# A change to a kernel

A Trainium2 kernel in raw Bass. Each change is traced through the code before it is run; then its result is given, and at the end why.

## The inputs

From the reference program:

~~~python
kernel_name = 'mk_dlrm_tower_d1_rec_r8_5430c8'
~~~

The reference program's inputs, by name, type and shape:

~~~text
dense_ctx: float32 [512, 16]
ids: int32 [512, 39]
tbl_0: float32 [1250, 16]
tbl_1: float32 [1250, 16]
tbl_2: float32 [1000, 16]
tbl_3: float32 [12500, 16]
tbl_4: float32 [125000, 16]
tbl_5: float32 [1250, 16]
tbl_6: float32 [1000, 16]
tbl_7: float32 [12500, 16]
tbl_8: float32 [12500, 16]
tbl_9: float32 [125000, 16]
tbl_10: float32 [125000, 16]
tbl_11: float32 [125000, 16]
tbl_12: float32 [12500, 16]
tbl_13: float32 [125000, 16]
tbl_14: float32 [1250, 16]
tbl_15: float32 [1250, 16]
tbl_16: float32 [1000, 16]
tbl_17: float32 [125000, 16]
tbl_18: float32 [1000, 16]
tbl_19: float32 [1250, 16]
tbl_20: float32 [12500, 16]
tbl_21: float32 [125000, 16]
tbl_22: float32 [1000, 16]
tbl_23: float32 [125000, 16]
tbl_24: float32 [1000, 16]
tbl_25: float32 [12500, 16]
tbl_26: float32 [1000, 16]
tbl_27: float32 [1000, 16]
tbl_28: float32 [12500, 16]
tbl_29: float32 [1250, 16]
tbl_30: float32 [1250, 16]
tbl_31: float32 [125000, 16]
tbl_32: float32 [1000, 16]
tbl_33: float32 [1000, 16]
tbl_34: float32 [1250, 16]
tbl_35: float32 [1250, 16]
tbl_36: float32 [1000, 16]
tbl_37: float32 [1250, 16]
tbl_38: float32 [1250, 16]
W_top1: float32 [400, 512]
b_top1: float32 [512]
W_top2: float32 [512, 256]
b_top2: float32 [256]
W_top3: float32 [256, 1]
L0_rec_W0: float32 [128, 1521]
L0_rec_b0: float32 [128]
L0_rec_W1: float32 [128, 4992]
L0_rec_b1: float32 [128]
L0_rec_W2: float32 [128, 4992]
L0_rec_b2: float32 [128]
~~~

## The kernel

This version passes the check below. Parts that the changes do not touch are left out, as marked.

~~~python
import concourse.bass as bass
from concourse import mybir
from contextlib import ExitStack
import numpy as np
F32 = mybir.dt.float32
F32R = mybir.dt.float32r
I32 = mybir.dt.int32
ALU = mybir.AluOpType
ACT = mybir.ActivationFunctionType
AX = mybir.AxisListType
VOCAB = [1250, 1250, 1000, 12500, 125000, 1250, 1000, 12500, 12500, 125000, 125000, 125000, 12500,
         125000, 1250, 1250, 1000, 125000, 1000, 1250, 12500, 125000, 1000, 125000, 1000, 12500, 1000,
         1000, 12500, 1250, 1250, 125000, 1000, 1000, 1250, 1250, 1000, 1250, 1250]
B, NF, D, H = 512, 39, 16, 128
CTX = 16
T1, T2 = 512, 256
P = 128
TB = P // D
TG = 4
GB = TB * TG
NG = B // GB
GC = GB * D
NJ = 40
NQ, QF = 4, 10
NSH = 3
NCH = 7
PP = NF * NSH
XROWS = 2 * NF - 20
XBASE = [17 - NSH * c for c in range(NCH - 1)] + [0]
SHIFTS = [[19 - base - r for r in range(NSH)] for base in XBASE]
NB = 7
# ... lines 32 to 93 stand in the diff
    return count(g, each // 2, each if par == 0 else each // 2)
def build(nc, table, ids, first_row, ident_in, w0a, w0b, w1, w2, b0, b1, b2,
          wt1, wt1c, bt1, wt2, bt2, wt3, ctx_t, xt, out):
    es = ExitStack()
    with es:
        def sb(name, shape, dt=F32):
            return es.enter_context(nc.sbuf_tensor(name, shape, dt))
        def pb(name):
            return es.enter_context(nc.psum_tensor(name, [P, 512], F32))
        def sem(name):
            return es.enter_context(nc.semaphore(name))
        w_hi = sb("w_hi", [P, NA * H], F32R)
        w_lo = sb("w_lo", [P, NA * H], F32R)
        w1b = sb("w1b", [P, NB, H])
# ... lines 108 to 117 stand in the diff
        acc = sb("acc", [P, 2, 512])
        x2 = sb("x2", [P, TG, H])
        rows = sb("rows", [P, 2, QF, D])
        emb_t = sb("emb_t", [P, 2, GC])
# ... lines 122 to 136 stand in the diff
        s_w0 = sem("s_w0")
        s_w1 = sem("s_w1")
        s_w1hi = sem("s_w1hi")
        s_w1lo = sem("s_w1lo")
        s_idx = sem("s_idx")
        s_rows = [sem("s_rows0"), sem("s_rows1")]
# ... lines 143 to 151 stand in the diff
        s_l0 = sem("s_l0")
        s_x1hi = sem("s_x1hi")
        s_x1f = sem("s_x1f")
        s_x1 = sem("s_x1")
        s_unit = sem("s_unit")
        s_embs = sem("s_embs")
        s_embd = sem("s_embd")
        s_y = sem("s_y")
        s_yb = sem("s_yb")
        s_scaled = sem("s_scaled")
        s_chain = sem("s_chain")
        s_outer = sem("s_outer")
        s_outer_sb = sem("s_outer_sb")
# ... lines 165 to 171 left out
        s_z = sem("s_z")
# ... lines 173 to 179 left out
        s_ysb = sem("s_ysb")
        s_out = sem("s_out")
# ... lines 182 to 190 stand in the diff
        w0b_raw = outer_flat[:, NA * H + NCH * H:NA * H + 2 * NCH * H]
        w0s_f = w0s[:, :, :].rearrange("p c h -> p (c h)")
        b0_c, b2_c, b0x, b2x = (bias[:, i:i + 1] for i in range(4))
        w2_hi_flat = x1_hi[:, :, :].rearrange("p a n -> p (a n)")
        w2_lo_flat = x1_lo[:, :, :].rearrange("p a n -> p (a n)")
        w2_hi = w2_hi_flat.rearrange("p (c h) -> p c h", c=8)
# ... lines 197 to 212 stand in the diff
            sp.dma_start(ids_sb[:, :], ids).then_inc(s_ids, 16)
            sp.dma_start(first_sb[:, :], first_row).then_inc(s_ids, 16)
            sp.dma_start(ident[:, :], ident_in).then_inc(s_const, 16)
            sp.dma_start(bias[:, 0:1], b0).then_inc(s_const, 16)
            sp.dma_start(bias[:, 1:2], b2).then_inc(s_const, 16)
# ... lines 218 to 224 stand in the diff
            sp.dma_start(w1b[:, :, :].rearrange("p c h -> p (c h)"), w1[:, 0:NB * H]).then_inc(s_const, 16)
            def spread(g, par):
                def to(q, base, n):
# ... lines 228 to 231 left out
                sp.dma_start(to(2, 0, QF), rows[2 * GB:3 * GB, par, :, :]).then_inc(s_xt, 16)
                sp.dma_start(to(3, QF, QF - 1), rows[3 * GB:4 * GB, par, 0:QF - 1, :]).then_inc(s_xt, 16)
# ... lines 234 to 269 stand in the diff
                    diagonal(g + 1, 1 - par)
            sp.wait_ge(s_rows[0], 16 * QF)
            spread(0, 0)
# ... lines 273 to 279 stand in the diff
            fetch(1, 1)
            sp.wait_ge(s_embs, 1)
            diagonal(0, 0)
            body(0, 0)
            with sp.Fori(0, 6) as pair:
                body(pair * 2 + 1, 1)
# ... lines 286 to 297 stand in the diff
            sp.dma_start(wt2_sb, wt2).then_inc(s_top, 16)
            sp.dma_start(ctx_sb[:, :], ctx_t).then_inc(s_top, 16)
            sp.wait_ge(s_ysb, 1)
            sp.dma_start(out, acc[0:1, 0, 0:B]).then_inc(s_out, 16)
# ... lines 302 to 316 stand in the diff
                if kind == "L":
                    pe.wait_ge(s_chain, chained(of, (KIND[a % NS], a // NS, a % NS)))
                elif kind == "B":
                    pe.wait_ge(s_chain, chained(of, ("F", a, 0)))
                elif kind == "E":
# ... lines 322 to 327 stand in the diff
                for t in range(TG):
# ... lines 329 to 349 stand in the diff
            def slot(g, par, s, o):
                t, k = divmod(s, NS)
                if s == 0:
                    pe.wait_ge(s_x1, count(g, 2, 1))
                if isinstance(g, int) and g == 0 and t == 0:
                    pe.wait_ge(s_w1lo, k + 1)
                hi = x1_hi[:, par, t * P:(t + 1) * P]
                lo = x1_lo[:, par, t * P:(t + 1) * P]
                c = slice(k * 512, (k + 1) * 512)
# ... lines 359 to 395 stand in the diff
            with pe.Fori(0, 6) as pair:
                body(pair * 2 + 1, 1)
# ... lines 398 to 433 stand in the diff
                        top1(m, 1, outer[:, NF, :])
                pe.wait_ge(s_w2lo, n + 1)
# ... lines 436 to 444 stand in the diff
            pe.wait_ge(s_z, 2)
            for m in range(4):
                top1(m, 2, x_sum2, stop=True).then_inc(s_h1ps, 1)
# ... lines 448 to 460 stand in the diff
        def _(act):
            def fields_out(g, par, ps):
                act.wait_ge(s_unit, count(g, 1, 1))
                if not (isinstance(g, int) and g < 2):
                    act.wait_ge(s_embd, count(g, 16 * TB, -16 * TB))
                    act.wait_ge(s_scaled, count(g, TG * NV, -TG * NV))
                    act.wait_ge(s_chain, chained(g - 2, ("R", TG - 1, 0)))
                nc.scalar.copy(embs[:, par, :, :].rearrange("p t f -> p (t f)"),
                               ps[:, 0:TG * NJ]).then_inc(s_embs, 1)
            def x1_out(g, par):
                act.wait_ge(s_l0, count(g, NCH, NCH))
                if not (isinstance(g, int) and g < 2):
                    act.wait_ge(s_y, count(g, SG, -SG))
                nc.scalar.activation(x1_hi[:, par, :], ps_x1[:, :], ACT.Identity, bias=b0_c,
                                     scale=1.0).then_inc(s_x1hi, 1)
            def x1_whole(g):
                act.wait_ge(s_x1, count(g, 2, 2))
                if not (isinstance(g, int) and g < 1):
                    act.wait_ge(s_prodb, count(g, NB, 0))
                nc.scalar.activation(x1f[:, :], ps_x1[:, :], ACT.Identity, bias=b0_c,
                                     scale=1.0).then_inc(s_x1f, 1)
# ... lines 482 to 491 stand in the diff
                    c = slice(i * H, (i + 1) * H)
                    last = nc.scalar.mul(ps[:, c], ps[:, c], embs[:, par, t, f + i:f + i + 1])
# ... lines 494 to 510 stand in the diff
            for k in range(NS):
                c = slice(k * 512, (k + 1) * 512)
                nc.scalar.copy(w_hi[:, c], w1_raw[:, c]).then_inc(s_w1hi, 1)
# ... lines 514 to 517 left out
            with act.Fori(0, 6) as pair:
                body(pair * 2 + 1, 1)
                body(pair * 2 + 2, 0)
            for g in range(13, NG):
                if g == NG - 1:
# ... lines 523 to 529 stand in the diff
            for n in range(NF // 3):
# ... lines 531 to 533 left out
                nc.scalar.copy(w2_hi_flat[:, k * H:(k + 2) * H], w2_raw[:, f * H:(f + 2) * H]).then_inc(s_w2hi, 1)
# ... lines 535 to 552 stand in the diff
                dve.wait_ge(s_x1hi, count(g, 1, 1))
                nc.vector.scalar_tensor_tensor(out=x1_lo[:, par, :], in0=ps_x1[:, :], scalar=b0_c,
                                               in1=x1_hi[:, par, :].bitcast(F32), op0=ALU.add,
                                               op1=ALU.subtract).then_inc(s_x1, 1)
                nc.vector.reduce_sum(z0[:, bass.ds(g * GB, GB)],
# ... lines 558 to 576 stand in the diff
                    if prev is not None and prev[0] in "VF" and i == 0:
                        after(g, prev)
                    elif prev is not None and prev[0] == "D":
# ... lines 580 to 607 stand in the diff
                            x1_low(g + 1, 1 - par)
# ... lines 609 to 623 stand in the diff
            for k in range(NS):
                dve.wait_ge(s_w1hi, k + 1)
                c = slice(k * 512, (k + 1) * 512)
# ... lines 627 to 634 stand in the diff
                body(pair * 2 + 1, 1)
# ... lines 636 to 650 stand in the diff
                    dve.wait_ge(s_ohi, 2 * n + i + 1)
                    nc.vector.tensor_tensor(o_lo[k], outer[:, 3 * n + 1 + i, :], o_hi[k].bitcast(F32),
                                            ALU.subtract).then_inc(s_olo, 1)
            for m in (1, 3):
                dve.wait_ge(s_h1ps, m + 1)
# ... lines 656 to 662 stand in the diff
            def gather(g, par, i):
                if i == 0:
                    if not (isinstance(g, int) and g < 2):
                        pool.wait_ge(s_xt, count(g, 96, -96))
                    pool.sem_inc(s_pool_passed)
                    nc.gpsimd.tensor_tensor(idx[:, par, :], ids_sb[:, bass.ds(g * QF, QF)], first_sb[:, :],
                                            ALU.add).then_inc(s_idx, 1)
                    pool.wait_ge(s_idx, count(g, 1, 1))
                    pool.sem_inc(s_pool_passed)
                nc.gpsimd.indirect_dma_start(
# ... lines 673 to 697 stand in the diff
                    gather(g, g % 2, i)
            body(0, 0, POOL_FIRST)
# ... lines 700 to 710 left out
def _layout(inputs):
# ... lines 712 to 716 left out
    first = np.zeros(NJ, np.int32)
# ... lines 718 to 723 left out
    done = set()
# ... lines 725 to 751 left out
def kernel(**inputs):
# ... lines 753 to 756 left out
    for name, a in _layout(inputs):
        a = np.ascontiguousarray(a)
        arrays[f"in_{name}"] = a
        args.append(nc.dram_tensor(f"in_{name}", a.shape, mybir.dt.from_np(a.dtype), kind="ExternalInput").ap())
    res = nc.dram_tensor("out_0", (1, B), F32, kind="ExternalOutput").ap()
    xt = nc.dram_tensor("xt", (XROWS + 1, B * D), F32).ap()
# ... lines 763 to 765 left out
~~~

## The check

Each version is built for the chip and then run in the instruction-level simulator with its race detector on. The run must end, and the outputs must be finite and agree with the reference within bounds. A version can fail by a data race, a semaphore race, a deadlock, NaN or inf, wrong values, a read of memory that it has not written, or a refusal by the build. The simulator fills memory that was never written with NaN and refuses most reads of bytes that still belong to an earlier tile.

## Change 1, to the kernel above

~~~diff
--- before.py
+++ after.py
@@ -32,62 +32,81 @@
 NA = NF - NB
 NS = NA // 4
 SG = TG * NS
-KIND = "DVVVDVVV"
+KIND = "VVDVVVDV"
 NV = KIND.count("V")
 YB = 7
-E_AT, E_ACT = 24.5, 24.5
-M_AT, M_FIRST = [0.6 + 2 * c for c in range(NCH)], [14.6 + 2 * c for c in range(NCH)]
-B_AT = [14, 18, 22, 26]
+TH = TB // 2
+LAG_V = 1.1
 B_PARTS = [(-0.3, range(0, 4)), (1.7, range(4, NB))]
-O_AT, O_ACT = [19.8, 23.8, 29.3, 37.3], [20.7, 24.7, 30.7, 38.7]
-X1_ACT, X1_DVE, X1F_ACT = 14.6, 16, 16.6
-X1_ACT_FIRST, X1_DVE_FIRST, X1F_ACT_FIRST = 28.6, 29.2, 30.6
-LAG_V = 1.1
-FIN_AT = [15, 19, 23, 27]
-def in_a_body(at):
-    return sorted((x % SG, x < SG, what) for x, what in at)
-def chain_order(x1_at):
-    at = [(x1_at, ("X", 0, 0))]
+MIDDLE = dict(m=[0.6 + 4.3 * c for c in range(NCH)], x1=(28.2, 28.8, 30.0), b=[14, 22, 30, 38],
+              f=[15, 23, 31, 39], o=[19.8, 26.8, 35.8, 43.8], e=19.5, n=[7.9, 15.9, 23.9, 31.9])
+FIRST = dict(MIDDLE, m=[14.6 + 2 * c for c in range(NCH)], x1=(28.6, 29.2, 30.6))
+LAST = dict(MIDDLE, b=[14, 18, 22, 26], f=[15, 19, 23, 27], o=[19.8, 24.8, 29.8, 40])
+O_ACT = 1.3
+def chain_order(at):
+    steps = [(at["x1"][1], ("X", 0, 0))]
     for t in range(TG):
         for k in range(NS):
-            at.append((t * NS + k + (LAG_V if KIND[k] == "V" else 0.2), (KIND[k], t, k)))
-        at.append((t * NS + NS - 1 + LAG_V + 0.05, ("R", t, 0)))
-        at.append((FIN_AT[t], ("F", t, 0)))
-    return in_a_body(at)
-CHAIN, CHAIN_FIRST = chain_order(X1_DVE), chain_order(X1_DVE_FIRST)
-CHAIN_AT, done = {}, [0, 0]
-for _, own, what in CHAIN:
-    done[own] += {"D": 4, "X": 0}.get(what[0], 1)
-    CHAIN_AT[what] = (sum(done), done[own], own)
-CHAINS, LATE = sum(done), done[0]
-TILE_CHAIN = [[w for _, _, w in sorted((not own, x, w) for x, own, w in CHAIN if w[0] != "X" and w[1] == t)]
-              for t in range(TG)]
+            steps.append((t * NS + k + (LAG_V if KIND[k] == "V" else 0.2), (KIND[k], t, k)))
+        steps.append((t * NS + NS - 1 + LAG_V + 0.05, ("R", t, 0)))
+        steps.append((at["f"][t], ("F", t, 0)))
+    return steps
+def pe_order(at):
+    steps = [(s, ("L", s, 0)) for s in range(SG)] + [(at["e"], ("E", 0, 0))]
+    steps += [(x, ("N", i, 0)) for i, x in enumerate(at["n"])]
+    steps += [(m, ("M", c, 0)) for c, m in enumerate(at["m"])]
+    steps += [(s + d + 0.01 * i, ("B", t, i)) for t, s in enumerate(at["b"]) for d, part in B_PARTS for i in part]
+    steps += [(s + d, (o, t, 0)) for t, s in enumerate(at["o"]) for o, d in (("O", 0), ("Q", 0.01))]
+    return steps
+def act_order(at):
+    steps = [(t * NS + k, ("V", t, k)) for t in range(TG) for k in range(NS) if KIND[k] == "V"]
+    steps += [(at["e"] + 0.5, ("E", 0, 0)), (at["x1"][0], ("X", 0, 0)), (at["x1"][2], ("Y", 0, 0))]
+    return steps + [(s + O_ACT, ("O", t, 0)) for t, s in enumerate(at["o"])]
+def in_bodies(order):
+    def late(at):
+        return [(x - SG, False, what) for x, what in order(at) if x >= SG]
+    def own(at):
+        return [(x, True, what) for x, what in order(at) if x < SG]
+    def sort(steps):
+        return [(mine, what) for x, mine, what in sorted(steps)]
+    return {"first": sort(own(FIRST) + late(MIDDLE)), "middle": sort(own(MIDDLE) + late(MIDDLE)),
+            "last": sort([(x, True, what) for x, what in order(LAST)] + late(MIDDLE))}
+def body_of(g):
+    return {0: "first", NG - 1: "last"}.get(g, "middle") if isinstance(g, int) else "middle"
+def there(g):
+    return not isinstance(g, int) or 0 <= g < NG
+PE_ORDER, ACT_ORDER, CHAIN = in_bodies(pe_order), in_bodies(act_order), in_bodies(chain_order)
+BANKED = {kind: [(what, own) for own, what in steps if what[0] in "LOQEN" or what[0] == "B" and what[2] == 0]
+          for kind, steps in PE_ORDER.items()}
+assert all(len(BANKED[kind]) % YB == 0 for kind in ("first", "middle"))
+assert [w for w, _ in BANKED["first"]] == [w for w, _ in BANKED["middle"]]
+def late_in_body(what):
+    return (what, False) in BANKED["middle"]
+def bank_number(g, what, own):
+    return BANKED[body_of(g)].index((what, own)) % YB
+def chain_counts(kind):
+    counts, n = {}, 0
+    for own, what in CHAIN[kind]:
+        if kind == "first" and not own:
+            continue
+        n += {"D": 4, "X": 0}.get(what[0], 1)
+        counts[own, what] = n
+    return counts, n
+CHAIN_AT = {kind: chain_counts(kind)[0] for kind in CHAIN}
+CHAINS = chain_counts("middle")[1]
+LATE = CHAINS - chain_counts("first")[1]
+def tile_chain(g, t):
+    own = [what for mine, what in CHAIN[body_of(g)] if mine and what[0] != "X" and what[1] == t]
+    after = [what for mine, what in CHAIN["middle"] if not mine and what[1] == t]
+    return own if body_of(g) == "last" else own + after
 def chained(g, what, before=0):
-    n, alone, own = CHAIN_AT[what]
-    if isinstance(g, int) and own and g == 0:
-        return alone - before
-    if isinstance(g, int) and not own and g == NG - 1:
-        return NG * CHAINS - LATE + alone - before
-    return count(g, CHAINS, n - before - LATE + (0 if own else CHAINS))
-def pe_order(m_at):
-    at = [(s, ("L", s, 0)) for s in range(SG)] + [(E_AT, ("E", 0, 0)), (SG - 0.1, ("N", 0, 0))]
-    at += [(m, ("M", c, 0)) for c, m in enumerate(m_at)]
-    at += [(s + d + 0.01 * i, ("B", t, i)) for t, s in enumerate(B_AT) for d, part in B_PARTS for i in part]
-    at += [(s, ("O", t, 0)) for t, s in enumerate(O_AT)]
-    return in_a_body(at)
-PE_ORDER, PE_FIRST = pe_order(M_AT), pe_order(M_FIRST)
-BANKED = [(what, own) for _, own, what in PE_ORDER if what[0] in "LOEN" or what[0] == "B" and what[2] == 0]
-BANK_AT = {what: i for i, (what, _) in enumerate(BANKED)}
-assert len(BANKED) % YB == 0
-def act_order(x1, x1f):
-    at = [(t * NS + k, ("V", t, k)) for t in range(TG) for k in range(NS) if KIND[k] == "V"]
-    at += [(E_ACT, ("E", 0, 0)), (x1, ("X", 0, 0)), (x1f, ("Y", 0, 0))]
-    at += [(s, ("O", t, 0)) for t, s in enumerate(O_ACT)]
-    return in_a_body(at)
-ACT_ORDER, ACT_FIRST = act_order(X1_ACT, X1F_ACT), act_order(X1_ACT_FIRST, X1F_ACT_FIRST)
+    own = (True, what) in CHAIN_AT[body_of(g)]
+    body = g if own else g + 1
+    n = CHAIN_AT[body_of(body)][own, what] - before
+    return n if isinstance(body, int) and body == 0 else count(body, CHAINS, n - LATE)
 SCALED_AT = {(t, k): t * NV + KIND[:k + 1].count("V") for t in range(TG) for k in range(NS)}
-POOL_ORDER = ("GG" + "FG" * 4 + "F" * 3 + "P" + "GP" * 4 + "PP")
-POOL_FIRST = ("F" * NB + "Q" * NCH + "G" * QF + "P" * NCH)
+POOL_ORDER = "ppFFFGFFGFFGPGPGPGPGPGGG"
+POOL_FIRST = "F" * NB + "Q" * NCH + "PGPGPGPGPG" + "G" * 5
 def count(g, per_group, within):
     return g * per_group + within
 def loads(g, par, each):
@@ -108,10 +127,11 @@
         w0s = sb("w0s", [P, NCH, H])
         outer = sb("outer", [P, NJ, B])
         outer_flat = outer[:, :, :].rearrange("p j b -> p (j b)")
-        xa = sb("xa", [P, 2, GC])
-        xb = sb("xb", [P, 2, NCH, GC])
-        xb_flat = xb[:, :, :, :].rearrange("p a c n -> p (a c n)")
-        xr = sb("xr", [P, NB, GC])
+        xa = sb("xa", [P, GC])
+        xbr = sb("xbr", [P, 3, NCH, GC])
+        xb = xbr[:, 0, :, :]
+        xr = [xbr[:, 1 + par, 0:NB, :] for par in range(2)]
+        xbr_flat = xbr[:, :, :, :].rearrange("p a c n -> p (a c n)")
         x1_hi = sb("x1_hi", [P, 2, GC], F32R)
         x1_lo = sb("x1_lo", [P, 2, GC], F32R)
         x1f = sb("x1f", [P, GC])
@@ -122,15 +142,16 @@
         emb_t_flat = emb_t[:, :, :].rearrange("p a n -> p (a n)")
         ctx_sb = sb("ctx_sb", [CTX, B])
         embs = sb("embs", [P, 2, TG, NJ])
-        embd = sb("embd", [P, 2, TG, TB, NJ])
+        embd = sb("embd", [P, 2, TG, TH, NJ])
         ids_sb = sb("ids_sb", [P, NG * QF], I32)
         first_sb = sb("first_sb", [P, QF], I32)
         idx = sb("idx", [P, 2, QF], I32)
         ident = sb("ident", [P, P])
         z0 = sb("z0", [P, B])
         bias = sb("bias", [P, 16])
-        b1z = sb("b1z", [P, 2, H])
-        y = [pb(f"y{i}") for i in range(YB)]
+        b1z = sb("b1z", [P, 512])
+        y_all = es.enter_context(nc.psum_tensor("y_all", [P, YB, 512], F32))
+        y = [y_all[:, i, :] for i in range(YB)]
         ps_x1 = pb("ps_x1")
         s_ids = sem("s_ids")
         s_const = sem("s_const")
@@ -143,9 +164,9 @@
         s_zero = sem("s_zero")
         s_w0sum = sem("s_w0sum")
         s_xt = sem("s_xt")
-        s_ab = [[sem(f"s_ab{par}_{c}") for c in range(NCH)] for par in range(2)]
+        s_ab = [sem(f"s_ab{c}") for c in range(NCH)]
         s_embt = [sem("s_embt0"), sem("s_embt1")]
-        s_xr = [sem(f"s_xr{i}") for i in range(NB)]
+        s_xr = [[sem(f"s_xr{par}_{i}") for i in range(NB)] for par in range(2)]
         s_prod = sem("s_prod")
         s_prod_first = sem("s_prod_first")
         s_prodb = sem("s_prodb")
@@ -182,9 +203,9 @@
         s_pe_passed = sem("s_pe_passed")
         s_sp_passed = sem("s_sp_passed")
         s_pool_passed = sem("s_pool_passed")
-        w2_raw = xb_flat[:, 0:NF * H]
-        wt1_sb = xb_flat[:, NF * H:NF * H + 3 * T1].rearrange("p (c n) -> p c n", c=3)
-        wt1c_sb = xb_flat[0:CTX, NF * H + 3 * T1:NF * H + 4 * T1]
+        w2_raw = xbr_flat[:, 0:NF * H]
+        wt1_sb = xbr_flat[:, NF * H:NF * H + 3 * T1].rearrange("p (c n) -> p c n", c=3)
+        wt1c_sb = xbr_flat[0:CTX, NF * H + 3 * T1:NF * H + 4 * T1]
         wt2_sb = emb_t_flat[:, 0:4 * T2].rearrange("p (c n) -> p c n", c=4)
         w1_raw = outer_flat[:, 0:NA * H]
         w0a_raw = outer_flat[:, NA * H:NA * H + NCH * H]
@@ -197,16 +218,24 @@
         w2_lo = w2_lo_flat.rearrange("p (c h) -> p c h", c=8)
         o_hi = [w_hi[:, i * B:(i + 1) * B] for i in range(8)]
         o_lo = [w_lo[:, i * B:(i + 1) * B] for i in range(8)]
-        x_sum0, x_sum2 = z0[:, :], xr[:, 4, :]
-        h1_sb = [xr[:, m, :] for m in range(4)]
-        h2_sb = [xr[:, 5 + m, :] for m in range(2)]
-        h1_ps = [y[6], ps_x1, y[0], y[1]]
-        h2_ps = y[4:6]
-        ps_last, ps_l2 = y[2], y[3]
-        def there(g):
-            return not isinstance(g, int) or 0 <= g < NG
-        def bank(what):
-            return y[BANK_AT[what] % YB]
+        x_sum0, x_sum2 = z0[:, :], xr[1][:, 4, :]
+        h1_sb = [xr[1][:, m, :] for m in range(4)]
+        h2_sb = [xr[1][:, 5 + m, :] for m in range(2)]
+        TAIL = len(BANKED["last"]) - 2
+        tail_banks = [(TAIL + n) % YB for n in range(6)]
+        h1_ps = [y[tail_banks[0]], ps_x1, y[tail_banks[1]], y[tail_banks[2]]]
+        last_outer, ps_l2 = tail_banks[4:6], y[tail_banks[3]]
+        h2_ps = [y[i] for i in last_outer]
+        ps_out = ps_l2
+        def bank(g, what, own=True):
+            return y[bank_number(g, what, own)]
+        def banks_of_outer(g, t, own):
+            if isinstance(g, int) and g == NG - 1 and own and t == TG - 1:
+                i, j = last_outer
+            else:
+                i, j = bank_number(g, ("O", t, 0), own), bank_number(g, ("Q", t, 0), own)
+            assert j == i + 1
+            return y_all[:, i:j + 1, 0:TH * NJ]
         block = es.enter_context(nc.Block())
         @block.sync
         def _(sp):
@@ -218,7 +247,7 @@
             sp.dma_start(bias[:, 4:8], bt1).then_inc(s_const, 16)
             sp.dma_start(bias[:, 8:10], bt2).then_inc(s_const, 16)
             sp.dma_start(bias[:, 10:12], wt3).then_inc(s_const, 16)
-            sp.dma_start(b1z[:, 0, :], b1.broadcast_to((P, H))).then_inc(s_const, 16)
+            sp.dma_start(b1z[:, 0:H], b1.broadcast_to((P, H))).then_inc(s_const, 16)
             sp.dma_start(w0a_raw, w0a).then_inc(s_w0, 16)
             sp.dma_start(w0b_raw, w0b).then_inc(s_w0, 16)
             sp.dma_start(w1_raw, w1[:, NB * H:NF * H]).then_inc(s_w1, 16)
@@ -234,36 +263,49 @@
             def fetch(g, par):
                 def rows_at(base, step):
                     return bass.AP(xt.tensor, g * GC + base * B * D, [[B * D, NF], [step * B * D, NSH], [1, GC]])
-                sp.dma_start(xa[0:PP, par, :], rows_at(19, 0)).then_inc(s_ab[par][0], 16)
+                first = isinstance(g, int) and g == 0
+                if not first:
+                    if isinstance(g, int) and g == 1:
+                        sp.wait_ge(s_prod_first, NCH)
+                    else:
+                        sp.wait_ge(s_prod, count(g, NCH, -NCH))
+                    sp.sem_inc(s_sp_passed)
+                sp.dma_start(xa[0:PP, :], rows_at(19, 0)).then_inc(s_ab[0], 16)
                 for c in range(NCH):
-                    sp.dma_start(xb[0:PP, par, c, :], rows_at(XBASE[c], 1)).then_inc(s_ab[par][c], 16)
+                    if not first:
+                        sp.wait_ge(s_l0, count(g, NCH, c + 1 - NCH))
+                        sp.sem_inc(s_sp_passed)
+                    sp.dma_start(xb[0:PP, c, :], rows_at(XBASE[c], 1)).then_inc(s_ab[c], 16)
+                if not (isinstance(g, int) and g < 2):
+                    sp.wait_ge(s_unit, count(g, 1, -1))
+                    sp.sem_inc(s_sp_passed)
                 sp.dma_start(emb_t[0:NF, par, :],
                              bass.AP(xt.tensor, g * GC + 19 * B * D, [[B * D, NF], [1, GC]])).then_inc(s_embt[par], 16)
-            def repeat(g):
+            def repeat(g, par):
                 for i in range(NB):
-                    sp.dma_start(xr[:, i, :], bass.AP(xt.tensor, g * GC + (19 + i) * B * D,
-                                                      [[0, P], [1, GC]])).then_inc(s_xr[i], 16)
+                    sp.dma_start(xr[par][:, i, :], bass.AP(xt.tensor, g * GC + (19 + i) * B * D,
+                                                           [[0, P], [1, GC]])).then_inc(s_xr[par][i], 16)
             def diagonal(g, par):
                 for b in range(TB):
                     p = slice(b * D, (b + 1) * D)
-                    sp.dma_start(embd[p, par, :, b, :], embs[p, par, :, :]).then_inc(s_embd, 16)
+                    sp.dma_start(embd[p, par, :, b % TH, :], embs[p, par, :, :]).then_inc(s_embd, 16)
             def body(g, par):
-                if not (isinstance(g, int) and g == 0):
-                    sp.wait_ge(s_yb, count(g, TG, 0))
-                    sp.sem_inc(s_sp_passed)
-                    repeat(g)
                 if there(g + 2):
                     sp.wait_ge(s_rows[par], loads(g, par, 16 * QF) + 16 * QF)
                     sp.sem_inc(s_sp_passed)
                     spread(g + 2, par)
+                if there(g + 1):
+                    if not (isinstance(g, int) and g == 0):
+                        sp.wait_ge(s_yb, count(g, TG, 0))
+                        sp.sem_inc(s_sp_passed)
+                    repeat(g + 1, 1 - par)
+                if there(g + 2):
                     sp.wait_ge(s_xt, count(g, 96, 3 * 96))
-                    sp.wait_ge(s_l0, count(g, NCH, NCH))
-                    sp.sem_inc(s_sp_passed)
-                    sp.wait_ge(s_unit, count(g, 1, 1))
                     sp.sem_inc(s_sp_passed)
                     fetch(g + 2, par)
                 if there(g + 1):
                     sp.wait_ge(s_embs, count(g, 1, 2))
+                    sp.wait_ge(s_embd, count(g, 16 * TB, 16 * TB))
                     if not (isinstance(g, int) and g == 0):
                         sp.wait_ge(s_outer, count(g, TG, 0))
                     sp.sem_inc(s_sp_passed)
@@ -273,7 +315,7 @@
             sp.wait_ge(s_zero, 1)
             sp.wait_ge(s_xt, 96)
             fetch(0, 0)
-            repeat(0)
+            repeat(0, 0)
             sp.wait_ge(s_rows[1], 16 * QF)
             spread(1, 1)
             sp.wait_ge(s_xt, 2 * 96)
@@ -286,12 +328,12 @@
                 body(pair * 2 + 2, 0)
             for g in range(13, NG):
                 body(g, g % 2)
-                if g == NG - 1:
-                    sp.wait_ge(s_l0, NCH * NG)
-                    sp.wait_ge(s_unit, NG)
-            for par in range(2):
-                for c in range(NCH):
-                    sp.wait_ge(s_ab[par][c], NG // 2 * (32 if c == 0 else 16))
+            sp.wait_ge(s_ab[0], NG * 32)
+            for c in range(1, NCH):
+                sp.wait_ge(s_ab[c], NG * 16)
+            sp.wait_ge(s_l0, NCH * NG)
+            sp.wait_ge(s_unit, NG)
+            sp.wait_ge(s_yb, TG * (NG - 1))
             sp.dma_start(w2_raw, w2).then_inc(s_w2, 16)
             sp.dma_start(wt1_sb, wt1).then_inc(s_top, 16)
             sp.dma_start(wt1c_sb, wt1c).then_inc(s_top, 16)
@@ -302,15 +344,16 @@
             sp.wait_ge(s_out, 16)
         @block.tensor
         def _(pe):
-            def bank_free(g, what):
-                i, gb = BANK_AT[what] - YB, g
+            def free_after(g, i):
+                gb, i = g, i - YB
                 while True:
                     if i < 0:
-                        i, gb = i + len(BANKED), gb - 1
-                    (kind, a, _), own = BANKED[i]
-                    of = gb if own else gb - 1
+                        gb = gb - 1
+                        i += len(BANKED[body_of(gb)])
                     if isinstance(gb, int) and gb < 0:
                         return
+                    (kind, a, _), own = BANKED[body_of(gb)][i]
+                    of = gb if own else gb - 1
                     if kind != "N" and there(of + 1 if kind == "E" else of):
                         break
                     i -= YB
@@ -322,6 +365,8 @@
                     pe.wait_ge(s_embs, count(of, 1, 2))
                 else:
                     pe.wait_ge(s_outer_sb, count(of, TG, a + 1))
+            def bank_free(g, what, own=True):
+                free_after(g, BANKED[body_of(g)].index((what, own)))
             def transposes(g, par, ps):
                 pe.wait_ge(s_embt[par], loads(g, par, 16))
                 pe.sem_inc(s_pe_passed)
@@ -329,21 +374,19 @@
                     last = nc.tensor.transpose(ps[:, t * NJ:(t + 1) * NJ], emb_t[0:NJ, par, t * P:(t + 1) * P],
                                                ident[0:NJ, 0:NJ])
                 last.then_inc(s_unit, 1)
-            def first_layer(g, par, c):
+            def first_layer(g, c):
                 if isinstance(g, int) and g == 0:
                     pe.wait_ge(s_prod_first, c + 1)
                 else:
                     pe.wait_ge(s_prod, count(g, NCH, c + 1 - NCH))
                     if c == 0:
                         pe.wait_ge(s_x1f, count(g, 1, 0))
-                nc.tensor.matmul(ps_x1[:, :], w0s[0:PP, c, :], xb[0:PP, par, c, :], start=(c == 0),
+                nc.tensor.matmul(ps_x1[:, :], w0s[0:PP, c, :], xb[0:PP, c, :], start=(c == 0),
                                  stop=(c == NCH - 1)).then_inc(s_l0, 1)
-            def summed_fields(g, t, i):
+            def summed_fields(g, par, t, i, ps):
                 if t == 0:
                     pe.wait_ge(s_prodb, count(g, NB, i + 1))
-                if i == 0:
-                    bank_free(g, ("B", t, 0))
-                mm = nc.tensor.matmul(bank(("B", t, 0))[:, 0:H], xr[:, i, t * P:(t + 1) * P], w1b[:, i, :],
+                mm = nc.tensor.matmul(ps[:, 0:H], xr[par][:, i, t * P:(t + 1) * P], w1b[:, i, :],
                                       start=(i == 0), stop=(i == NB - 1))
                 if i == NB - 1:
                     mm.then_inc(s_yb, 1)
@@ -359,37 +402,46 @@
                 nc.tensor.matmul(o, hi, w_hi[:, c], start=True, stop=False)
                 nc.tensor.matmul(o, hi, w_lo[:, c], start=False, stop=False)
                 nc.tensor.matmul(o, lo, w_hi[:, c], start=False, stop=True).then_inc(s_y, 1)
-            def outer_product(g, par, t, ps):
-                pe.wait_ge(s_chain, chained(g, TILE_CHAIN[t][-1]))
-                if t == 0:
-                    pe.wait_ge(s_embd, count(g, 16 * TB, 16 * TB))
-                nc.tensor.matmul(ps[:, 0:TB * NJ], x2[:, t, :],
-                                 embd[:, par, t, :, :].rearrange("p b j -> p (b j)"),
-                                 start=True, stop=True).then_inc(s_outer, 1)
+            def outer_half(g, par, t, half, ps):
+                if half == 0:
+                    pe.wait_ge(s_chain, chained(g, tile_chain(g, t)[-1]))
+                    if t == 0:
+                        pe.wait_ge(s_embd, count(g, 16 * TB, 16 * TB))
+                p = slice(half * TH * D, (half + 1) * TH * D)
+                mm = nc.tensor.matmul(ps[:, 0:TH * NJ], x2[p, t, :],
+                                      embd[p, par, t, :, :].rearrange("p b j -> p (b j)"),
+                                      start=True, stop=True)
+                if half:
+                    mm.then_inc(s_outer, 1)
             def step(g, par, own, what):
                 kind, a, i = what
+                of, of_par = (g, par) if own else (g - 1, 1 - par)
+                if not there(of):
+                    return
                 if kind == "L":
                     bank_free(g, what)
-                    slot(g, par, a, bank(what)[:, :])
+                    slot(g, par, a, bank(g, what))
                 elif kind == "E" and there(g + 1):
                     bank_free(g, what)
-                    transposes(g + 1, 1 - par, bank(what))
+                    transposes(g + 1, 1 - par, bank(g, what))
                 elif kind == "M" and there(g + 1):
-                    first_layer(g + 1, 1 - par, a)
+                    first_layer(g + 1, a)
                 elif kind == "B":
-                    summed_fields(g, a, i)
-                elif kind == "O":
-                    of, of_par = (g, par) if own else (g - 1, 1 - par)
-                    if there(of):
-                        bank_free(g, what)
-                        outer_product(of, of_par, a, bank(what))
+                    if i == 0:
+                        bank_free(g, what, own)
+                    summed_fields(of, of_par, a, i, bank(g, ("B", a, 0), own))
+                elif kind in "OQ":
+                    bank_free(g, what, own)
+                    outer_half(of, of_par, a, int(kind == "Q"), bank(g, what, own))
             def body(g, par):
-                for _, own, what in PE_FIRST if isinstance(g, int) and g == 0 else PE_ORDER:
+                for own, what in PE_ORDER[body_of(g)]:
+                    if isinstance(g, int) and g == NG - 1 and own and what[0] in "OQ" and what[1] == TG - 1:
+                        continue
                     step(g, par, own, what)
             pe.wait_ge(s_const, 8 * 16)
             pe.wait_ge(s_w0sum, 1)
             for c in range(NCH):
-                first_layer(0, 0, c)
+                first_layer(0, c)
             transposes(0, 0, y[YB - 1])
             pe.wait_ge(s_embs, 1)
             body(0, 0)
@@ -398,36 +450,25 @@
                 body(pair * 2 + 2, 0)
             for g in range(13, NG):
                 body(g, g % 2)
-            def last_free(ps):
-                (kind, a, _), _ = [(w, own) for i, (w, own) in enumerate(BANKED)
-                                   if y[i % YB] is ps and w[0] not in "EN"][-1]
-                if kind == "L":
-                    pe.wait_ge(s_chain, chained(NG - 1, (KIND[a % NS], a // NS, a % NS)))
-                elif kind == "B":
-                    pe.wait_ge(s_chain, chained(NG - 1, ("F", a, 0)))
-                else:
-                    pe.wait_ge(s_outer_sb, (NG - 1) * TG + a + 1)
             def top1(m, chunk, x, start=False, stop=False):
                 w = wt1c_sb if chunk is None else wt1_sb[:, chunk, :]
                 return nc.tensor.matmul(h1_ps[m][:, :], w[:, m * P:(m + 1) * P], x, start=start, stop=stop)
             pe.wait_ge(s_top, 4 * 16)
             pe.wait_ge(s_z, 1)
             for m in range(4):
-                if h1_ps[m] is not ps_x1:
-                    last_free(h1_ps[m])
+                if m != 1:
+                    free_after(NG - 1, TAIL + max(m - 1, 0))
                 top1(m, 0, x_sum0, start=True)
-            pe.wait_ge(s_chain, chained(NG - 1, TILE_CHAIN[TG - 1][-1]))
-            last_free(ps_last)
-            nc.tensor.matmul(ps_last[:, 0:TB * NJ], x2[:, TG - 1, :],
-                             embd[:, 1, TG - 1, :, :].rearrange("p b j -> p (b j)"),
-                             start=True, stop=True).then_inc(s_outer, 1)
+            for half in range(2):
+                free_after(NG - 1, TAIL + 4 + half)
+                outer_half(NG - 1, 1, TG - 1, half, y[last_outer[half]])
             for m in range(3):
                 top1(m, None, ctx_sb[:, :])
-            last_free(ps_l2)
+            free_after(NG - 1, TAIL + 3)
             pe.wait_ge(s_w2, 16)
             pe.wait_ge(s_outer_sb, NG * TG)
             for n in range(NF // 3):
-                nc.tensor.matmul(ps_l2[:, :], w2_raw[:, 3 * n * H:(3 * n + 1) * H], outer[:, 3 * n, :],
+                nc.tensor.matmul(ps_l2, w2_raw[:, 3 * n * H:(3 * n + 1) * H], outer[:, 3 * n, :],
                                  start=(n == 0), stop=False)
                 if n == 0:
                     for m in range(4):
@@ -436,9 +477,9 @@
                 for i in range(2):
                     k = n % 4 * 2 + i
                     pe.wait_ge(s_olo, 2 * n + i + 1)
-                    nc.tensor.matmul(ps_l2[:, :], w2_hi[:, k, :], o_hi[k], start=False, stop=False)
-                    nc.tensor.matmul(ps_l2[:, :], w2_lo[:, k, :], o_hi[k], start=False, stop=False)
-                    last = nc.tensor.matmul(ps_l2[:, :], w2_hi[:, k, :], o_lo[k], start=False,
+                    nc.tensor.matmul(ps_l2, w2_hi[:, k, :], o_hi[k], start=False, stop=False)
+                    nc.tensor.matmul(ps_l2, w2_lo[:, k, :], o_hi[k], start=False, stop=False)
+                    last = nc.tensor.matmul(ps_l2, w2_hi[:, k, :], o_lo[k], start=False,
                                             stop=(n == NF // 3 - 1 and i == 1))
                 last.then_inc(s_l2, 1)
             top1(3, None, ctx_sb[:, :])
@@ -448,13 +489,13 @@
             for c in range(4):
                 pe.wait_ge(s_h1d if c % 2 else s_h1a, c // 2 + 1)
                 for m in range(2):
-                    last = nc.tensor.matmul(h2_ps[m][:, :], wt2_sb[:, c, m * P:(m + 1) * P], h1_sb[c],
+                    last = nc.tensor.matmul(h2_ps[m], wt2_sb[:, c, m * P:(m + 1) * P], h1_sb[c],
                                             start=(c == 0), stop=(c == 3))
                     if c == 3:
                         last.then_inc(s_h2ps, 1)
             for c in range(2):
                 pe.wait_ge(s_h2d if c else s_h2a, 1)
-                last = nc.tensor.matmul(ps_last[0:1, :], bias[:, 10 + c:11 + c], h2_sb[c],
+                last = nc.tensor.matmul(ps_out[0:1, :], bias[:, 10 + c:11 + c], h2_sb[c],
                                         start=(c == 0), stop=(c == 1))
             last.then_inc(s_yps, 1)
         @block.scalar
@@ -482,10 +523,10 @@
             def outer_out(g, t, ps):
                 n = count(g, TG, t)
                 act.wait_ge(s_outer, n + 1)
-                nc.scalar.copy(outer[:, :, bass.ds(n * TB, TB)],
-                               ps[:, 0:TB * NJ].rearrange("p (b j) -> p j b", b=TB)).then_inc(s_outer_sb, 1)
+                to = outer[:, :, bass.ds(n * TB, TB)].rearrange("p j (h b) -> p j h b", h=2)
+                nc.scalar.copy(to, ps.rearrange("p h (b j) -> p j h b", b=TH)).then_inc(s_outer_sb, 1)
             def scale(g, par, t, k):
-                ps = bank(("L", t * NS + k, 0))
+                ps = bank(g, ("L", t * NS + k, 0))
                 act.wait_ge(s_y, count(g, SG, t * NS + k + 1))
                 f = NB + 4 * k
                 for i in range(4):
@@ -494,17 +535,17 @@
                 last.then_inc(s_scaled, 1)
             def body(g, par):
                 act.wait_ge(s_embs, count(g, 1, 1))
-                for _, own, (kind, a, k) in ACT_FIRST if isinstance(g, int) and g == 0 else ACT_ORDER:
+                for own, (kind, a, k) in ACT_ORDER[body_of(g)]:
                     if kind == "V":
                         scale(g, par, a, k)
                     elif kind == "E" and there(g + 1):
-                        fields_out(g + 1, 1 - par, bank(("E", 0, 0)))
+                        fields_out(g + 1, 1 - par, bank(g, ("E", 0, 0)))
                     elif kind == "X" and there(g + 1):
                         x1_out(g + 1, 1 - par)
                     elif kind == "Y" and there(g + 1):
                         x1_whole(g + 1)
                     elif kind == "O" and there(g if own else g - 1):
-                        outer_out(g if own else g - 1, a, bank(("O", a, 0)))
+                        outer_out(g if own else g - 1, a, banks_of_outer(g, a, own))
             act.wait_ge(s_const, 8 * 16)
             nc.scalar.mul(bias[:, 2:4], bias[:, 0:2], float(D))
             act.wait_ge(s_w1, 16)
@@ -523,7 +564,6 @@
                     act.wait_ge(s_x1, 2 * NG)
                     nc.scalar.activation(x_sum0, z0[:, :], ACT.Identity, bias=b0x, scale=1.0).then_inc(s_z, 1)
                 body(g, g % 2)
-            outer_out(NG - 1, TG - 1, ps_last)
             act.wait_ge(s_w2, 16)
             act.wait_ge(s_y, SG * NG)
             act.wait_ge(s_outer_sb, NG * TG)
@@ -535,18 +575,18 @@
                 for i in range(2):
                     nc.scalar.copy(o_hi[k + i], outer[:, f + i, :]).then_inc(s_ohi, 1)
             act.wait_ge(s_l2, NF // 3)
-            nc.scalar.activation(x_sum2, ps_l2[:, :], ACT.Identity, bias=b2x, scale=1.0).then_inc(s_z, 1)
+            nc.scalar.activation(x_sum2, ps_l2, ACT.Identity, bias=b2x, scale=1.0).then_inc(s_z, 1)
             for m in (0, 2):
                 act.wait_ge(s_h1ps, m + 1)
                 nc.scalar.activation(h1_sb[m], h1_ps[m][:, :], ACT.Relu, bias=bias[:, 4 + m:5 + m],
                                      scale=1.0).then_inc(s_h1a, 1)
             act.wait_ge(s_h2ps, 1)
-            nc.scalar.activation(h2_sb[0], h2_ps[0][:, :], ACT.Relu, bias=bias[:, 8:9],
+            nc.scalar.activation(h2_sb[0], h2_ps[0], ACT.Relu, bias=bias[:, 8:9],
                                  scale=1.0).then_inc(s_h2a, 1)
             act.wait_ge(s_yps, 1)
-            nc.scalar.copy(acc[0:1, 0, 0:B], ps_last[0:1, :]).then_inc(s_ysb, 1)
-        def product(eng, par, c):
-            return eng.tensor_tensor(xb[0:PP, par, c, :], xb[0:PP, par, c, :], xa[0:PP, par, :], ALU.mult)
+            nc.scalar.copy(acc[0:1, 0, 0:B], ps_out[0:1, :]).then_inc(s_ysb, 1)
+        def product(eng, c):
+            return eng.tensor_tensor(xb[0:PP, c, :], xb[0:PP, c, :], xa[0:PP, :], ALU.mult)
         @block.vector
         def _(dve):
             def x1_low(g, par):
@@ -558,19 +598,20 @@
                                      ps_x1[:, :].rearrange("p (b d) -> p b d", d=D),
                                      axis=AX.X).then_inc(s_x1, 1)
             def after(g, what, before=0):
-                v = chained(g, what, before)
-                if not (isinstance(v, int) and v <= 0):
-                    dve.wait_ge(s_chain, v)
-            def previous(what):
-                i = TILE_CHAIN[what[1]].index(what)
-                return TILE_CHAIN[what[1]][i - 1] if i else None
-            def multiply_add(g, par, t, k):
-                ps, a = bank(("L", t * NS + k, 0)), acc[:, t % 2, :]
-                prev = previous(("D", t, k))
+                if there(g):
+                    dve.wait_ge(s_chain, chained(g, what, before))
+            def previous(g, what):
+                steps = tile_chain(g, what[1])
+                i = steps.index(what)
+                return steps[i - 1] if i else None
+            def acc_free(g, t):
+                after(*((g, ("R", t - 2, 0)) if t >= 2 else (g - 1, ("R", t + 2, 0))))
+            def multiply_add(g, par, t, k, ps):
+                a = acc[:, t % 2, :]
+                prev = previous(g, ("D", t, k))
                 dve.wait_ge(s_y, count(g, SG, t * NS + k + 1))
                 if prev is None:
-                    of = (g, t - 2) if t >= 2 else (g - 1, t + 2)
-                    after(of[0], ("R", of[1], 0))
+                    acc_free(g, t)
                 f = NB + 4 * k
                 for i in range(4):
                     c = slice(i * H, (i + 1) * H)
@@ -580,28 +621,32 @@
                         after(g, prev, 3 - i)
                     nc.vector.scalar_tensor_tensor(
                         out=a[:, c], in0=ps[:, c], scalar=embs[:, par, t, f + i:f + i + 1],
-                        in1=b1z[:, min(i, 1), :] if prev is None else a[:, c],
+                        in1=b1z[:, c] if prev is None else a[:, c],
                         op0=ALU.mult, op1=ALU.add).then_inc(s_chain, 1)
-            def add(g, par, t, k):
-                ps, a = bank(("L", t * NS + k, 0)), acc[:, t % 2, :]
+            def add(g, par, t, k, ps):
+                a = acc[:, t % 2, :]
+                prev = previous(g, ("V", t, k))
                 dve.wait_ge(s_scaled, count(g, TG * NV, SCALED_AT[t, k]))
-                after(g, previous(("V", t, k)))
-                nc.vector.tensor_tensor(a, ps[:, :], a, ALU.add).then_inc(s_chain, 1)
+                if prev is None:
+                    acc_free(g, t)
+                else:
+                    after(g, prev)
+                nc.vector.tensor_tensor(a, ps, b1z[:, :] if prev is None else a, ALU.add).then_inc(s_chain, 1)
             def sum_up(g, t):
-                after(g, previous(("R", t, 0)))
+                after(g, previous(g, ("R", t, 0)))
                 if not (isinstance(g, int) and g < 1):
                     dve.wait_ge(s_outer, count(g, TG, t + 1 - TG))
                 nc.vector.reduce_sum(x2[:, t, :], acc[:, t % 2, :].rearrange("p (i h) -> p h i", i=4),
                                      axis=AX.X).then_inc(s_chain, 1)
-            def add_fields(g, t):
+            def add_fields(g, t, ps):
                 dve.wait_ge(s_yb, count(g, TG, t + 1))
-                prev = previous(("F", t, 0))
+                prev = previous(g, ("F", t, 0))
                 after(g, prev)
                 to = x2[:, t, :] if prev[0] == "R" else acc[:, t % 2, 0:H]
-                nc.vector.tensor_tensor(to, bank(("B", t, 0))[:, 0:H], to, ALU.add).then_inc(s_chain, 1)
+                nc.vector.tensor_tensor(to, ps[:, 0:H], to, ALU.add).then_inc(s_chain, 1)
             def body(g, par):
                 dve.wait_ge(s_embs, count(g, 1, 1))
-                for _, own, (kind, t, k) in CHAIN_FIRST if isinstance(g, int) and g == 0 else CHAIN:
+                for own, (kind, t, k) in CHAIN[body_of(g)]:
                     of, of_par = (g, par) if own else (g - 1, 1 - par)
                     if kind == "X":
                         if there(g + 1):
@@ -609,15 +654,17 @@
                     elif not there(of):
                         continue
                     elif kind == "D":
-                        multiply_add(of, of_par, t, k)
+                        multiply_add(of, of_par, t, k, bank(of, ("L", t * NS + k, 0)))
                     elif kind == "V":
-                        add(of, of_par, t, k)
+                        add(of, of_par, t, k, bank(of, ("L", t * NS + k, 0)))
                     elif kind == "R":
                         sum_up(of, t)
+                    elif ("B", t, 0) in [what for mine, what in PE_ORDER[body_of(of)] if mine]:
+                        add_fields(of, t, bank(of, ("B", t, 0)))
                     else:
-                        add_fields(of, t)
+                        add_fields(of, t, bank(of + 1, ("B", t, 0), False))
             nc.vector.memset(embd[:, :, :, :, :].rearrange("p a t b j -> p (a t b j)"), 0.0)
-            nc.vector.memset(b1z[:, 1, :], 0.0)
+            nc.vector.memset(b1z[:, H:], 0.0)
             nc.vector.memset(emb_t[32:NJ, :, :].rearrange("p a n -> p (a n)"), 1.0).then_inc(s_zero, 1)
             dve.wait_ge(s_w0, 32)
             nc.vector.tensor_tensor(w0s_f, w0a_raw, w0b_raw, ALU.add).then_inc(s_w0sum, 1)
@@ -627,8 +674,8 @@
                 nc.vector.tensor_tensor(w_lo[:, c], w1_raw[:, c], w_hi[:, c].bitcast(F32),
                                         ALU.subtract).then_inc(s_w1lo, 1)
             for c in range(NCH):
-                dve.wait_ge(s_ab[0][c], 32 if c == 0 else 16)
-                product(nc.vector, 0, c).then_inc(s_prod_first, 1)
+                dve.wait_ge(s_ab[c], 32 if c == 0 else 16)
+                product(nc.vector, c).then_inc(s_prod_first, 1)
             x1_low(0, 0)
             body(0, 0)
             with dve.Fori(0, 6) as pair:
@@ -636,15 +683,6 @@
                 body(pair * 2 + 2, 0)
             for g in range(13, NG):
                 body(g, g % 2)
-            for _, own, (kind, t, k) in CHAIN:
-                if own:
-                    continue
-                if kind == "V":
-                    add(NG - 1, 1, t, k)
-                elif kind == "R":
-                    sum_up(NG - 1, t)
-                else:
-                    add_fields(NG - 1, t)
             for n in range(NF // 3):
                 for i in range(2):
                     k = n % 4 * 2 + i
@@ -656,7 +694,7 @@
                 nc.vector.tensor_scalar(h1_sb[m], h1_ps[m][:, :], bias[:, 4 + m:5 + m], 0.0, op0=ALU.add,
                                         op1=ALU.max).then_inc(s_h1d, 1)
             dve.wait_ge(s_h2ps, 2)
-            nc.vector.tensor_scalar(h2_sb[1], h2_ps[1][:, :], bias[:, 9:10], 0.0, op0=ALU.add,
+            nc.vector.tensor_scalar(h2_sb[1], h2_ps[1], bias[:, 9:10], 0.0, op0=ALU.add,
                                     op1=ALU.max).then_inc(s_h2d, 1)
         @block.gpsimd
         def _(pool):
@@ -673,25 +711,28 @@
                     out=rows[:, par, i, :], out_offset=None, in_=table,
                     in_offset=bass.IndirectOffsetOnAxis(ap=idx[:, par, i:i + 1], axis=0)
                 ).then_inc(s_rows[par], 16)
-            def pairs(g, par, c):
-                pool.wait_ge(s_ab[par][c], loads(g, par, 32 if c == 0 else 16))
-                product(nc.gpsimd, par, c).then_inc(s_prod, 1)
-            def fields(g, i):
+            def pairs(g, c):
+                pool.wait_ge(s_ab[c], count(g, 32, 32) if c == 0 else count(g, 16, 16))
+                product(nc.gpsimd, c).then_inc(s_prod, 1)
+            def fields(g, par, i):
                 if i == 0:
                     pool.wait_ge(s_x1f, count(g, 1, 1))
-                pool.wait_ge(s_xr[i], count(g, 16, 16))
-                nc.gpsimd.tensor_tensor(xr[:, i, :], xr[:, i, :], x1f[:, :], ALU.mult).then_inc(s_prodb, 1)
+                pool.wait_ge(s_xr[par][i], loads(g, par, 16))
+                nc.gpsimd.tensor_tensor(xr[par][:, i, :], xr[par][:, i, :], x1f[:, :],
+                                        ALU.mult).then_inc(s_prodb, 1)
             def body(g, par, order=POOL_ORDER):
                 for n, what in enumerate(order):
                     i = order[:n].count(what)
                     if what == "G" and there(g + 3):
                         gather(g + 3, 1 - par, i)
                     elif what == "P" and there(g + 2):
-                        pairs(g + 2, par, i)
+                        pairs(g + 2, i)
                     elif what == "Q":
-                        pairs(g + 1, 1 - par, i)
+                        pairs(g + 1, i)
+                    elif what == "p" and there(g + 1):
+                        pairs(g + 1, order.count("P") + i)
                     elif what == "F":
-                        fields(g, i)
+                        fields(g, par, i)
             pool.wait_ge(s_ids, 32)
             for g in range(3):
                 for i in range(QF):
~~~

### Trace

**Step 1. Hunks in order.**
- Constants: KIND becomes "VVDVVVDV", TH=4, and there are three schedules FIRST/MIDDLE/LAST. BANKED, CHAIN, `chained`, `tile_chain` and the pool orders are rebuilt.
- SBUF: xa becomes single. xb (one plane) and xr (two planes) live in `xbr`. embd is halved, b1z is [P,512].
- PSUM: `y_all` [P,7,512] plus ps_x1.
- Semaphores: s_ab is 7, s_xr is 2x7.
- Tail aliases: w2_raw and wt1 over xbr, h1/h2/x_sum2 over xr[1], tail banks computed.
- SP: `fetch` has inner waits, `repeat(g+1)` runs one group ahead, diagonal waits s_embd, final waits change.
- PE: `free_after`, `outer_half` (O and Q), new tail.
- ACT: outer_out reads two banks.
- DVE: a V step may open a tile; `add_fields` picks its bank.
- Pool: p/P split, fields by parity.

**Step 2. Bank list.** NS=8, SG=32. Middle body, sorted: L0-L3 are 0-3, late O2/Q2 4,5, L4 6, L5 7, late B3 8, L6,L7 9,10, N0 11, L8-L11 12-15, late O3/Q3 16,17, L12,L13 18,19, B0 20, L14,L15 21,22, N1 23, L16-L19 24-27, E 28, O0/Q0 29,30, L20,L21 31,32, B1 33, L22,L23 34,35, N2 36, L24-L26 37-39, O1/Q1 40,41, L27-L29 42-44, B2 45, L30,L31 46,47, N3 48. That is 49 = 7*7, so both asserts hold; FIRST changes only M and x1, which are not banked. Does `assert j == i + 1` hold? O2 (4,5), O3 (2,3), O0 (1,2), O1 (5,6): yes.

**Step 3. Last body.** B0 20, B1 26, E 29, O0 30/31 (banks 2,3), B2 34, O1 39/40 (4,5), B3 42, L26-L29 43-46, O2 47/48 (5,6), L30,L31 49,50, N3 51, O3/Q3 52/53. Length 54, TAIL=52, tail_banks = 3,4,5,6,0,1. h1_ps takes 3, ps_x1, 4, 5; ps_l2 is 6; last_outer is 0,1. `free_after(NG - 1, TAIL + ...)` looks back seven: 45 (L28), 46 (L29), 47 (O2), 48 (Q2), 49 (L30), 50 (L31). Each lookup names the true last user of its bank.

**Step 4. free_after over edges.** At body 0, late entries have of=-1 and are skipped, then gb<0 returns. Bank 6 held the initial transposes, closed by `pe.wait_ge(s_embs, 1)`. At symbolic g=1, indices 0-6 look to 42-48 of body 0: L27, L28, L29, B2, L30, L31, and N3, which steps on to Q1. All are own steps, so no negative group is asked for. In body 15, index 36 meets E; `there(16)` is false, so it falls to L15. Sound.

**Step 5. Chain counts.** Per group: 4*(6 V + 2*4 D + R + F) = 64. Late in the middle: V(3,7) at 0.1, R3 at 0.15, F3 at 7. LATE=3, and body 0 ends at 61 = 64-3. Could a symbolic query of group 0 disagree with "first"? `acc_free(g - 1)` asks R2, placed after all three late steps, so middle n minus 3 equals the first count; R3 is late and resolves to body 1. Bank waits ask only L27 and later. For group 14 late steps the "last" table is used, with the same positions. In LAST, F2 (23) precedes R2 (24.15) and F3 (27) precedes R3; `previous` gives D, so both add into acc, and the next V waits on F. Agreed.

**Step 6. V opening a tile.** `b1z[:, :] if prev is None else a`: b1 fills 0:H by DMA, and the memset fills H:512. The DMA is counted in s_const; ACT waits 128 before s_embs can reach 1, and DVE waits s_embs. One PSUM input and one SBUF input, legal. acc reuse is closed by R t-2 or the previous group's R t+2.

**Step 7. xa/xb single.** fetch(1): s_prod_first 7, then xb[c] after s_l0 c+1. fetch(2): s_prod 7 (all of pairs(1)), xb[c] after s_l0 8+c, which is first_layer(1,c). fetch(15): s_prod 98, s_l0 99+c. Could two fetches share s_ab[c] in flight? Each next xb DMA follows a matmul that followed the product that waited s_ab[c], and the next xa DMA follows the products themselves, so no.

**Step 8. Pool.** POOL_ORDER has 2 p, 7 F, 10 G, 5 P; POOL_FIRST has 7 F, 7 Q, 5 P, 10 G. Body 0 makes pairs(1,0..6) and (2,0..4); body 1 makes (2,5),(2,6),(3,0..4). s_prod rises in the order PE expects. Deadlock question: P4 in body g needs M4 at 17.8 of PE body g; M5 and M6 need p, at the head of the pool body, whose fetches needed M5 and M6 of the previous body. No cycle. In body 0, M0 at 14.6 waits Q0, which waits fetch(1), which waits only prologue work.

**Step 9. xr and SP order.** repeat(g+1) overwrites the plane of g-1 after s_yb 4g; B3(g-1) is late at 7.7 in PE body g, with nothing waiting on that repeat before body g+1. Its xt rows were covered by the previous body's s_xt 96(g+2). diagonal(g+1) now sits behind M6 at 26.4, while its reader O0(g+1) is in PE body g+1 at 19.8. s_outer 4g guards embd.

**Step 10. DVE/PE stalls.** F0 at 15 waits B0 part two at 15.7; PE between needs L10, L11 consumed, earlier in DVE order. F1 at 23 waits 23.7: L23 needs ACT E at 20.0. F2 at 31 waits 31.7: L31 needs ACT O1 at 28.1. F3 at 7 waits 7.7: L6, L7 need D2 and V3. LAST F3 at 27 waits 27.7: L26 needs L23's V7 at 24.1, L27 needs O0's copy at 21.1. All move forward.

**Step 11. Halved outer product.** Block b of 16 partitions goes to slot b%4; each half contracts 64 partitions into 160 columns, so values match. Row tiles 0-63 and 64-127 may run concurrently; the Trainium skill (PSUM page) makes different row tiles in one bank a collision, but O and Q are in distinct banks. s_outer rides on Q only; the TensorE page says matmuls complete in program order. ACT reads two banks in one instruction, which the Advanced Engine Details page permits; (h b) order maps back to b = 4h+b'. x2 and both banks stay held until s_outer or s_outer_sb.

**Step 12. Tail aliases.** w2 and wt1 end at 4992+2048=7040 floats, below 7168 where xr[1] begins. They cover xb (s_l0 112) and xr[0], last read by B3(14): `sp.wait_ge(s_yb, TG * (NG - 1))` = 60. h1/h2/x_sum2 in xr[1] follow all B(15) matmuls in PE order. h2_ps on banks 0,1 follows s_outer_sb 64. ps_out reuses ps_l2 after s_z 2. ACT's O3 at 41.3 in body 15 reads last_outer, filled by the PE tail, which needs nothing later from ACT.

**Step 13. add_fields bank.** B3 of a middle group is late: `bank(of + 1, ("B", t, 0), False)` gives 8%7=1, matching PE's bank(g, ..., own). For group 15 it is own, index 42, bank 0 on both sides.

**Step 14. Space.** xbr equals the old xb+xr; xa loses 2048 B, embd 5120 B, b1z gains 1024 B. PSUM is 7+1 banks. The semaphore total is unchanged.

**Step 15. Weighing.** No fault was found. The riskiest new access is the w2/wt1 load over xr[0] while group 14's late B3 may still read; the s_yb 60 wait closes it. What remains open is small: hidden lines and how the builder takes a two-bank PSUM operand. The forecast is a pass.

Verdict before the run: it passes the check (chance of passing: 87 in 100).

### Result

The version passed the check. It also gave the right result on a Trainium2 chip.

## Why change 1 passed

A near version failed with a semaphore race:

~~~text
SemaphoreRace: SP (I-588) increments semaphore 144:s_embd from 1920 to 1936 and is not ordered after PE (I-1870)'s wait for it >= 1920, which can be met by SP (I-568) (incremented it to 1808), SP (I-569) (incremented it to 1824), SP (I-570) (incremented it to 1840), SP (I-571) (incremented it to 1856), SP (I-572) (incremented it to 1872), SP (I-573) (incremented it to 1888), SP (I-574) (incremented it to 1904), SP (I-575) (incremented it to 1920) and also by SP (I-569) (incremented it to 1824), SP (I-570) (incremented it to 1840), SP (I-571) (incremented it to 1856), SP (I-572) (incremented it to 1872), SP (I-573) (incremented it to 1888), SP (I-574) (incremented it to 1904), SP (I-575) (inc [cut]
~~~

From that version to this one:

~~~diff
--- before.py
+++ after.py
@@ -306,4 +306,5 @@
                 if there(g + 1):
                     sp.wait_ge(s_embs, count(g, 1, 2))
+                    sp.wait_ge(s_embd, count(g, 16 * TB, 16 * TB))
                     if not (isinstance(g, int) and g == 0):
                         sp.wait_ge(s_outer, count(g, TG, 0))
~~~

The weakest place is `s_embd`, shared by the diagonal copies of every group. PE's wait in `outer_half` must mean "all eight DMAs of this group landed"; for group 14 it is 1920 = 14*128+128.

In the kernel before the change, E_AT 24.5 came after the first outer product at 19.8, so `s_embs` g+2 implied that PE had passed its `s_embd` wait. Now `e=19.5` puts the transposes before O0 at 19.8, and `s_embs` proves this no longer.

For g up to 13, `fetch(g + 2, par)` still holds SP until M6 at 26.4 (26.6 in body 0), after O0. At g=14 `there(g + 2)` is false, so no fetch stands in the way, and `s_outer` 56 covers only group 13. The added `sp.wait_ge(s_embd, count(g, 16 * TB, 16 * TB))` waits for 1920 before `diagonal(15)` starts.

The near version lacks only that line. Its message names SP's increment from 1920 to 1936, likely the first copy of `diagonal(15)`, as not ordered after PE's wait for 1920. The message supplies the race rule; the Trainium skill's DMA page gives the chip reason: a later DMA's engine completions can fill an earlier DMA's count. The near version on a chip: not run.

The trace in hindsight. The forecast was right. The bank, chain and tail recounts (steps 2 to 5, 12, 13) carried it, but the place where the near version broke got no proper test. Step 9 says "diagonal(g+1) now sits behind M6 at 26.4". That is true only for g up to 13: at g=14 there is no `fetch`, and what orders `diagonal(15)` is the added `s_embd` wait for 1920, which no numbered step ran by hand; step 1 merely listed it. Step 9's "s_outer 4g guards embd" protects the bytes, not the count. The pass on simulator and chip settles step 15's doubts about hidden lines and the two-bank PSUM operand for this build.

To carry over. When a schedule change moves an instruction whose completion indirectly ordered DMAs sharing one semaphore, recheck in every body, above all the last ones where guarded blocks drop out, that the earlier group's full count is waited for before the next group's DMAs start.
